# A change to a kernel

A Trainium2 kernel in raw Bass. Each change is traced through the code before it is run; then its result is given, and at the end why.

## The inputs

From the reference program:

~~~python
kernel_name = 'mk_flamingo_gated_d2_seqx_r8_c0b0f7'
~~~

The reference program's inputs, by name, type and shape:

~~~text
x: float32 [64, 64, 256]
ctx_512: float32 [64, 64, 64]
g_xattn: float32 [2]
g_ffn: float32 [2]
L0_ffn_gate_w: float32 [64, 256]
L0_ffn_gu_w: float32 [64, 128, 256]
L0_ffn_dp_w: float32 [64, 256, 64]
L0_ffn_sh_gate_w: float32 [64, 256]
L0_ffn_sh_up_w: float32 [64, 256]
L0_ffn_sh_down_w: float32 [256, 64]
L0_ffn_sh_gate1_w: float32 [1, 256]
L1_xattn_Wc: float32 [256, 256]
L1_xattn_bc: float32 [256]
L1_ffn_w_fc: float32 [1024, 256]
L1_ffn_w_proj: float32 [256, 1024]
~~~

## The kernel

This version passes the check below. Parts that the changes do not touch are left out, as marked.

~~~python
# ... lines 1 to 3 stand in the diff
ALU = mybir.AluOpType
ACT = mybir.ActivationFunctionType
AX = mybir.AxisListType
F32 = mybir.dt.float32
F16 = mybir.dt.float16
BF16 = mybir.dt.bfloat16
RMAX = bass.bass_isa.ReduceOp.max
P = 128
B, S, H = 64, 64, 256
C = 64
NT = B * S // P
G = 4
E, I = 64, 64
NPAIR = E // 2
CH = 512
NCH = B * S // CH
TPC = CH // P
KT = H // P
FF = 1024
NF = FF // P
NWB = 4
PW = KT * 2 * P + H
# ... lines 26 to 32 left out
def const_columns():
    at, out = 0, {}
    for name, width in (("ident", P), ("mask0", 8), ("mask1", 4), ("neg0", 8), ("neg1", 4),
# ... lines 36 to 39 left out
def const_table():
# ... lines 41 to 43 left out
    def put(name, block):
        a, w = cols[name]
        t[:, a:a + w] = block.reshape(P, w)
    put("ident", np.eye(P))
    for layer, (nk, d) in enumerate(LAYERS):
        k = np.arange(nk)[None, :]
        put(f"mask{layer}", (r % C) // d == k)
        put(f"neg{layer}", np.where(r < C, r // d == k, -1.0 * (r - C == k)))
        pair = np.arange(nk // 2)[None, :, None]
        head = 2 * pair + (r[:, :, None] >= S)
# ... lines 54 to 59 stand in the diff
    eng.sem_inc(side, 1)
def inside(t):
    return not known(t) or 0 <= t < NT
def past(t, n):
    return not known(t) or t >= n
def sweep(eng, step, last):
    for t in range(-3, 4):
        step(t, t % 2)
    with eng.Fori(4, NT - 5, 2) as t:
        step(t, 0)
# ... lines 70 to 85 left out
def flamingo_block(nc, x_in, ctx, ctxT, gates, consts, wpairs, wsmall, wshdown, wc_in, bc_in, wfc_in, wproj_in, out):
# ... lines 87 to 89 left out
    x = sb("x", [P, NT, H])
    cst = sb("cst", [P, CW])
    region = sb("region", [P, NPAIR * PW * 2], F16)
    WH = region[:, 0:NPAIR * PW].rearrange("p (n w) -> p n w", w=PW)
    WL = region[:, NPAIR * PW:2 * NPAIR * PW].rearrange("p (n w) -> p n w", w=PW)
# ... lines 95 to 103 left out
    shd_h = sb("shd_h", [I, H], F16)
    shd_l = sb("shd_l", [I, H], F16)
# ... lines 106 to 113 left out
    def carve(shape, dt=F32):
        n = int(np.prod(shape))
        size = 4 if dt == F32 else 2
        a = used[0]
        used[0] += -(-n * size // 64) * 16
        assert used[0] <= arena_bytes // 4, used[0] * 4
        v = arena[:, a:a + -(-n * size // 4)]
        if dt != F32:
            v = v.bitcast(dt)
        if len(shape) == 2:
            v = v.rearrange("p (a b) -> p a b", b=shape[1])
        if len(shape) == 3:
            v = v.rearrange("p (a b c) -> p a b c", b=shape[1], c=shape[2])
        if len(shape) == 4:
            v = v.rearrange("p (a b c d) -> p a b c d", b=shape[1], c=shape[2], d=shape[3])
        return v
    W0 = C + 8
    XG = [carve([G, C + W0]) for _ in range(2)]
    Q1 = [carve([G, P], F16) for _ in range(2)]
    Q2 = [carve([G, P], F16) for _ in range(2)]
    KD1 = [carve([2, 8 * S], F16) for _ in range(2)]
    KD2 = [carve([2, 8 * S], F16) for _ in range(2)]
    VD = [carve([2, 4 * W0]) for _ in range(2)]
    EX = [carve([512]) for _ in range(4)]
    PVS = carve([G, P])
    RC = carve([G, 8])
    ON = [carve([H]) for _ in range(2)]
    ont_at = used[0]
    stage = [carve([PW]) for _ in range(2)]
    used[0] = ont_at
# ... lines 144 to 156 stand in the diff
    IL = [carve([CH], F16) for _ in range(3)]
# ... lines 158 to 163 stand in the diff
    YO = [carve([H]) for _ in range(TPC)]
    CX = [arena[:, n * 2 * CH:(n + 1) * 2 * CH] for n in range(2)]
    UX = [arena[:, n * 2 * CH:(n + 1) * 2 * CH] for n in range(2, 4)]
    fr = region[:, :].bitcast(F32)
    XF = fr[:, 0:KT * NT * P].rearrange("p (k n) -> p k n", k=KT)
    WF = fr[:, 8192:8192 + KT * FF]
    WP = fr[:, 10240:10240 + NF * H]
    wc = fr[:, 22528:23040].rearrange("p (k h) -> p k h", k=KT)
    bc, bcg = fr[:, 23040:23296], fr[:, 23296:23552]
# ... lines 173 to 176 left out
    WP8 = hb[:, 10240:10240 + NF * H].rearrange("p (f h) -> p f h", f=NF)
    H8 = [hb[:, 12288 + 4096 * n:12288 + 4096 * (n + 1)].rearrange("p (f t) -> p f t", f=NF) for n in range(2)]
    bank = [nc.alloc_psum_tensor(f"bank{n}", [P, 512], F32) for n in range(8)]
# ... lines 180 to 182 left out
    ident = cv("ident")
# ... lines 184 to 186 left out
    d_x, d_kt, d_ctx = ([sem(f"{n}{part}") for part in range(2)] for n in ("d_x", "d_kt", "d_ctx"))
    FIRST = ((0, 8), (8, B))
    d_wsm, d_wf, d_wp = (sem(n) for n in ("d_wsm", "d_wf", "d_wp"))
    stored = [sem(f"stored{i}") for i in range(TPC)]
# ... lines 191 to 194 left out
    lnames = ("stats", "mv", "ve", "rs", "twice", "out")
# ... lines 196 to 201 left out
    KF = region[:, NPAIR * PW * 2 - 2 * B * S:].bitcast(F32)
    smf = region[:, NPAIR * PW * 2 - 2 * B * S - 2 * (KT * SMW + H):NPAIR * PW * 2 - 2 * B * S].bitcast(F32)
    STAT_BASE = [0, NT, 2 * NT, 0]
    LNS = [LNA, LNA, LNA, LND]
    xv = x_in.rearrange("(n p) h -> p n h", p=P)
    ov = out.rearrange("(n p) h -> p n h", p=P)
    def tile_x(t):
        return x[:, bass.ds(t, 1), :].rearrange("p a h -> p (a h)") if not known(t) else x[:, t, :]
    def attention_shape(layer):
# ... lines 211 to 217 stand in the diff
    ST = NPAIR + 1
    fnames = ("tp_ready", "xf_ready", "am_done", "amx", "ams", "abs_ready", "c_done", "u_done", "x8_ready",
              "wam", "wamx", "was", "wabs", "wc_done", "wu_done", "w8_ready", "hm_done", "hmx",
              "hr", "fs", "h_ready", "r_ready", "hs_ready", "hc_done", "hu_done", "h8_ready", "y_ready", "y_done")
    F = {n: sem("f_" + n) for n in fnames}
    with nc.Block() as block:
        @block.sync
        def _(sp):
            sp.dma_start(cst[:, :], consts).then_inc(d_small, 16)
            sp.dma_start(x[:, 0:4, :], xv[:, 0:4, :]).then_inc(d_x[0], 16)
            for n, g in enumerate(gates):
                sp.dma_start(gate[:, 2 * n:2 * n + 2], g.rearrange("(a d) -> a d", a=1).to_broadcast([P, 2])).then_inc(d_small, 16)
            for part, (b0, b1) in enumerate(FIRST):
                for half in range(2):
                    sp.dma_start(KF[half * C:(half + 1) * C, b0 * S:b1 * S], ctxT[:, b0 * S:b1 * S]).then_inc(d_kt[part], 16)
                for half in range(2):
                    sp.dma_start(V[half * S:(half + 1) * S, b0:b1, :], ctx[b0:b1].rearrange("b t c -> t b c")).then_inc(d_ctx[part], 16)
            sp.dma_start(x[:, 4:NT, :], xv[:, 4:NT, :]).then_inc(d_x[1], 16)
            sp.dma_start(smf[:, 0:KT * SMW], wsmall).then_inc(d_wsm, 16)
            sp.dma_start(smf[0:I, KT * SMW:KT * SMW + H], wshdown).then_inc(d_wsm, 16)
# ... lines 238 to 249 left out
            def route(c):
                sp.wait_ge(M["wts_ready"], (c + 1) * TPC)
                stand_alone(sp, side_s)
                sp.dma_start(routing[bass.ds(c, 1)].rearrange("a e t -> (a e) t"), WNT[0:E, :]).then_inc(routed, 16)
                sp.wait_ge(routed, 16 * (c + 1))
                stand_alone(sp, side_s)
            def spread(c, back, ahead):
                for s in range(NPAIR):
# ... lines 258 to 260 left out
                    for half in range(2):
                        sp.dma_start(WB[s % NWB][half * I:(half + 1) * I, :],
                                     routing[bass.ds(c, 1), 2 * s + half, :].to_broadcast([I, CH])).then_inc(d_wb[s % NWB], 16)
                if ahead:
                    route(c + 1)
            route(0)
# ... lines 267 to 269 left out
            sp.dma_start(bc, bc_in.rearrange("(a d) -> a d", a=1).to_broadcast([P, H])).then_inc(d_late, 16)
            sp.dma_start(WF, wfc_in).then_inc(d_wf, 16)
            sp.dma_start(WP, wproj_in).then_inc(d_wp, 16)
            with sp.Fori(0, NCH) as c:
                for i in range(TPC):
                    sp.wait_ge(F["y_done"], c * TPC + i + 1)
                    stand_alone(sp, side_s)
                    sp.dma_start(ov[:, bass.ds(c * TPC + i, 1), :].rearrange("p a h -> p (a h)"), YO[i]).then_inc(stored[i], 16)
            for i in range(TPC):
                sp.wait_ge(stored[i], 16 * NCH)
        @block.gpsimd
        def _(pool):
# ... lines 282 to 286 left out
            def rstd(t, j, layer):
                n, l = STAT_BASE[layer] + t + 1, LNS[layer]
                pool.wait_ge(l["mv"], n)
                pool.tensor_tensor(ve[:, j, :], mv[:, j, 1:2], epsilon[:, :], ALU.add).then_inc(l["ve"], 1)
                pool.wait_ge(l["ve"], n)
                pool.tensor_tensor(rs[:, j, :], ve[:, j, :], neghalf[:, :], ALU.pow).then_inc(l["rs"], 1)
            def attention(layer, a):
                nk, d, npair, w, _, _ = attention_shape(layer)
                mask, neg = cv(f"mask{layer}"), cv(f"neg{layer}")
# ... lines 296 to 304 left out
                def diagonal(t, dst, keys, m, done):
                    for b in range(2):
                        pool.tensor_tensor(dst[:, b, 0:nk * S].rearrange("p (k t) -> p k t", k=nk),
                                           keys[:, bass.ds(t * 2 + b, 1), :].to_broadcast([P, nk, S]),
                                           m.unsqueeze(2).to_broadcast([P, nk, S]), ALU.mult).then_inc(done, 1)
                def step(t, j):
# ... lines 311 to 313 left out
                    if inside(t + 2):
                        if past(t, 0):
# ... lines 316 to 319 left out
                        diagonal(t + 2, KD1[j], KH, mask, a["kd_ready"])
                    if layer == 1 and inside(t - 2):
                        rstd(t - 2, 2 + j, 3)
                    if inside(t + 3):
                        rstd(t + 3, 1 - j, 0 if layer == 0 else 2)
                    if inside(t + 2):
                        diagonal(t + 2, KD2[j], KL, neg, a["kl_ready"])
                    if layer == 1 and inside(t):
                        pool.wait_ge(LNA["out"], STAT_BASE[2] + t + 1)
                        pool.tensor_tensor(tile_x(t), tile_x(t), bcg, ALU.add).then_inc(a["bias_in"], 1)
                    if inside(t + 2):
                        if past(t, 0):
                            pool.wait_ge(a["pv_ready"], t + 1)
                        for b in range(2):
                            pool.tensor_tensor(VD[j][:, b, 0:npair * w].rearrange("p (n w) -> p n w", w=w)[:, :, 0:C],
                                               V[:, bass.ds((t + 2) * 2 + b, 1), :].to_broadcast([P, npair, C]),
                                               vmask.rearrange("p (n c) -> p n c", c=C), ALU.mult).then_inc(a["vd_ready"], 1)
                sweep(pool, step, LAST[layer])
            attention(0, A[0])
            def low(n, s):
# ... lines 340 to 346 stand in the diff
                    if ahead and s % 8 == 0 and s < NPAIR:
                        i = s // 8
                        rstd((c + 1) * TPC + i, i % 2, 1)
            chunks(pool, chunk)
            attention(1, A[1])
            pool.wait_ge(F["am_done"], NT + 1)
            pool.partition_all_reduce(FS[:, 3:4], FS[:, 0:1], P, RMAX).then_inc(F["amx"], 1)
            def rounded_x(c, j):
                pool.wait_ge(F["u_done"], c + 1)
# ... lines 356 to 360 left out
            def rounded(c, j):
                if past(c, 2):
                    pool.wait_ge(F["y_ready"], (c - 1) * TPC)
# ... lines 364 to 368 left out
        def _(act):
            act.wait_ge(d_small, 16 * 3)
            act.activation(tg[:, :], gate[:, :], ACT.Tanh).then_inc(tanh_done, 1)
            for part, (b0, b1) in enumerate(FIRST):
                act.wait_ge(d_kt[part], 32)
                act.copy(KH[:, b0:b1, :].rearrange("p b t -> p (b t)"), KF[:, b0 * S:b1 * S]).then_inc(kt_hi, 1)
            def attention(layer, a):
                nk, d, npair, w, nmx, nsc = attention_shape(layer)
                def exps(t, j, u):
                    n = t * 2 * nsc + u
                    back = 4 // (2 * nsc)
                    if past(t, back):
                        act.wait_ge(a["pv_ready"], t - back + 1)
                    act.wait_ge(a["sc_ready"], n + 1)
                    act.activation(EX[(u + (0 if nsc == 2 else 2 * j)) % 4], bank[4 + u % 2][:, :], ACT.Exp,
                                   scale=d ** -0.5).then_inc(a["ex_ready"], 1)
                def step(t, j):
# ... lines 386 to 395 left out
                    if layer == 0 and inside(t):
                        act.wait_ge(d_w, 16 * (t + 1))
                        act.copy(WH[:, bass.ds(t, 1), :].rearrange("p a w -> p (a w)"), stage[j]).then_inc(whi_done, 1)
# ... lines 399 to 401 left out
                    if inside(t + 2):
                        if past(t, 0):
                            act.wait_ge(a["sc_ready"], (t + 1) * 2 * nsc)
                        act.wait_ge(a["t1_ready"], t + 3)
                        act.copy(Q1[j], bank[0][:, :].rearrange("p (g s) -> p g s", g=G)).then_inc(a["q_hi"], 1)
                    if layer == 1 and inside(t - 1):
                        act.wait_ge(a["ont_ready"], t)
                        act.copy(ONT[1 - j], bank[7][:, 0:H].rearrange("p (k t) -> p k t", k=KT)).then_inc(a["onts_ready"], 1)
                    if inside(t + 1):
                        act.wait_ge(a["t2_ready"], t + 2)
                        act.copy(Q2[1 - j][0:w], bank[1][0:w, :].rearrange("p (g s) -> p g s", g=G)).then_inc(a["q2_ready"], 1)
                    if inside(t):
                        act.wait_ge(a["pv_ready"], t + 1)
                        if past(t, 1):
                            act.wait_ge(a["ot_ready"], t)
                        act.copy(PVS[0:w].rearrange("p g (b s) -> p g b s", b=2),
                                 bank[6][0:w, :].rearrange("p (b g s) -> p g b s", b=2, g=G)).then_inc(a["pvs_ready"], 1)
                    if layer == 1 and inside(t - 3):
                        act.wait_ge(F["tp_ready"], t - 2)
# ... lines 421 to 446 stand in the diff
                    rows = P if s < NPAIR else I
                    act.wait_ge(M["g_ready"], base + s + 1)
                    if back or s >= 2:
                        act.wait_ge(M["in_ready"], base + max(s - 1, 0))
                    act.activation(SL[s % 2][0:rows, :], bank[s % 2][0:rows, :], ACT.Silu).then_inc(M["sl_ready"], 1)
                def high(s):
                    rows = P if s < NPAIR else I
                    act.wait_ge(M["in_ready"], base + s + 1)
                    if back or s >= 3:
                        act.wait_ge(M["dn_done"], base + s - 2)
                    act.copy(IH[s % 3][0:rows, :], IN[s % 2][0:rows, :]).then_inc(M["ih_ready"], 1)
                for s in range(ST):
                    if s == NPAIR:
                        act.wait_ge(M["z_ready"], c + 1)
                        act.activation(SG[0:I, :], bank[4][0:I, :], ACT.Sigmoid).then_inc(M["sg_ready"], 1)
                    silu(s)
                    if s >= 1:
                        high(s - 1)
# ... lines 465 to 475 stand in the diff
                    act.wait_ge(M["ft_ready"], c * TPC)
                for k in range(KT):
                    act.mul(DT[:, k, :], bank[5 + k][:, :], tg[:, 2:3]).then_inc(M["dt_ready"], 1)
            chunks(act, chunk)
            attention(1, A[1])
            act.wait_ge(F["ams"], 4)
            act.wait_ge(F["xf_ready"], NT)
            def magnitudes(c, j):
                if past(c, 2):
# ... lines 485 to 489 left out
            def squares(c, j):
                def square(f):
                    n = c * NF + f
                    act.wait_ge(F["r_ready"], n + 1)
                    if past(c, 1) or f >= 4:
                        act.wait_ge(F["hu_done"], n - 3)
                    act.activation(HS[f % 4], R[f % 4], ACT.Square).then_inc(F["hs_ready"], 1)
                for f in range(NF):
                    if past(c, 1) or f >= 4:
# ... lines 499 to 506 left out
        def _(dve):
            def low_keys(part):
                b0, b1 = FIRST[part]
                dve.wait_ge(kt_hi, part + 1)
                dve.tensor_tensor(KL[0:C, b0:b1, :].rearrange("p b t -> p (b t)"), KF[0:C, b0 * S:b1 * S],
                                  KH[0:C, b0:b1, :].rearrange("p b t -> p (b t)"), ALU.subtract).then_inc(kv_ready, 1)
            def small_halves():
                dve.wait_ge(d_wsm, 32)
                dve.tensor_copy(small_h[:, :, :].rearrange("p k w -> p (k w)"), smf[:, 0:KT * SMW]).then_inc(sm_hi, 1)
                dve.tensor_copy(shd_h[:, :], smf[0:I, KT * SMW:KT * SMW + H]).then_inc(sm_hi, 1)
# ... lines 517 to 519 left out
                dve.tensor_tensor(shd_l[:, :], smf[0:I, KT * SMW:KT * SMW + H], shd_h[:, :], ALU.subtract).then_inc(sm_ready, 1)
            def stats(t, j, layer):
                n, l = STAT_BASE[layer] + t + 1, LNS[layer]
                dve.bn_stats(st[:, j, :], tile_x(t)).then_inc(l["stats"], 1)
                dve.wait_ge(l["stats"], n)
                stand_alone(dve, side_v)
                dve.bn_aggr(mv[:, j, :], st[:, j, :]).then_inc(l["mv"], 1)
            def norm(t, j, layer, dst, src):
                l = LNS[layer]
                dve.wait_ge(l["rs"], STAT_BASE[layer] + t + 1)
                for d in dst[:-1]:
                    dve.tensor_scalar(d, src, mv[:, j, 0:1], rs[:, j, :], ALU.subtract, ALU.mult).then_inc(l["twice"], 1)
                dve.tensor_scalar(dst[-1], src, mv[:, j, 0:1], rs[:, j, :], ALU.subtract, ALU.mult).then_inc(l["out"], 1)
            def biggest(dst, src, done):
                dve.tensor_reduce(dst, src, AX.X, ALU.max, apply_absolute_value=True).then_inc(done, 1)
            def weight_scales(t):
# ... lines 536 to 540 left out
                else:
                    dve.wait_ge(F["wamx"], 1)
                    dve.tensor_scalar(FS[:, 9:11], FS[:, 4:6], 1.0 / FP8_MAX, 1e-6, ALU.mult, ALU.max).then_inc(F["was"], 1)
                    dve.wait_ge(F["was"], 1)
                    dve.reciprocal(FS[:, 12:14], FS[:, 9:11]).then_inc(F["was"], 1)
                    dve.wait_ge(F["was"], 2)
                    dve.tensor_scalar(FS[:, 18:20], FS[:, 12:14], GRID, None, ALU.mult).then_inc(F["was"], 1)
            def quantise(src, inv, cc, uu, n, kind):
# ... lines 549 to 551 left out
                dve.scalar_tensor_tensor(uu, src, inv, cc, ALU.mult, ALU.add).then_inc(F[kind + "u_done"], 1)
            def attention(layer, a):
# ... lines 554 to 559 left out
                else:
                    dve.wait_ge(M["ft_done"], NT)
                    dve.wait_ge(d_late, 16 * 2)
                    dve.tensor_scalar(bcg, bc, tg[:, 1:2], None, ALU.mult).then_inc(bcg_done, 1)
# ... lines 564 to 566 left out
                def maxima(t, j, u):
                    n = t * nmx + u + 1
                    dve.wait_ge(a["mx_ready"], n)
                    dve.tensor_reduce(XG[j][:, u * gpu:(u + 1) * gpu, 2 * C:C + w],
                                      bank[2 + u % 2][:, :].rearrange("p (g k t) -> p g k t", g=gpu, t=S),
                                      AX.X, ALU.max).then_inc(a["mx_done"], 1)
                def step(t, j):
# ... lines 574 to 578 left out
                    if inside(t - 1):
                        o = bank[7][:, 0:G * w].rearrange("p (g w) -> p g w", g=G)
                        dve.wait_ge(a["ot_ready"], t)
                        dve.reciprocal(RC[:, :, 0:nk], o[:, :, C:w]).then_inc(a["rc_done"], 1)
                        dve.wait_ge(a["rc_done"], t)
                        if layer == 1 and past(t, 3):
                            dve.wait_ge(a["ont_ready"], t - 2)
                        dve.tensor_tensor(heads(ON[1 - j]), o[:, :, 0:C].rearrange("p g (k d) -> p g k d", d=d),
                                          RC[:, :, 0:nk].unsqueeze(3).to_broadcast([P, G, nk, d]), ALU.mult).then_inc(a["on_ready"], 1)
# ... lines 588 to 590 left out
                    if layer == 1 and inside(t - 2):
                        dve.wait_ge(a["x_done"], t - 1)
                        stand_alone(dve, side_v)
                        stats(t - 2, 2 + j, 3)
                    if inside(t + 3):
# ... lines 596 to 599 left out
                        stats(t + 3, 1 - j, ln)
                    if inside(t - 1) and layer == 0:
                        dve.wait_ge(a["on_ready"], t)
                        dve.scalar_tensor_tensor(tile_x(t - 1), ON[1 - j], tg[:, 0:1], tile_x(t - 1), ALU.mult, ALU.add).then_inc(a["x_done"], 1)
# ... lines 604 to 611 left out
                    if inside(t + 3):
                        if past(t, -1):
                            dve.wait_ge(a["t2_ready"], t + 2)
                        norm(t + 3, 1 - j, ln, [XG[1 - j][:, :, r * C:(r + 1) * C].rearrange("p g (k d) -> p g k d", d=d) for r in range(2)],
                             heads(tile_x(t + 3)))
                    if layer == 1 and inside(t - 2):
                        if past(t, 4):
                            dve.wait_ge(F["tp_ready"], t - 3)
                        norm(t - 2, 2 + j, 3, [XD[j]], tile_x(t - 2))
                        dve.wait_ge(LND["out"], t - 1)
                        dve.tensor_reduce(AM[:, bass.ds(t - 2, 1)], XD[j], AX.X, ALU.max, apply_absolute_value=True).then_inc(F["am_done"], 1)
                    if inside(t - 1) and layer == 1:
                        dve.wait_ge(a["y_ready"], t)
                        dve.wait_ge(a["bias_in"], t)
                        dve.scalar_tensor_tensor(tile_x(t - 1), bank[1][:, 0:H], tg[:, 1:2], tile_x(t - 1), ALU.mult, ALU.add).then_inc(a["x_done"], 1)
                    if layer == 1 and known(t) and 0 <= t < 4:
                        src = (WF, WP)[t // 2][:, (t % 2) * 2 * CH:(t % 2 + 1) * 2 * CH]
                        dst = (WF8, WP8)[t // 2].rearrange("p k f -> p (k f)")[:, (t % 2) * 2 * CH:(t % 2 + 1) * 2 * CH]
                        quantise(src, FS[:, 12 + t // 2:13 + t // 2], CW8[t % 2], UW8[t % 2], t, "w")
                        dve.wait_ge(F["wu_done"], t + 1)
                        dve.tensor_tensor(dst, UW8[t % 2], CW8[t % 2], ALU.subtract).then_inc(F["w8_ready"], 1)
                    if layer == 0 and known(t) and t == 0:
                        low_keys(1)
                        small_halves()
                sweep(dve, step, LAST[layer])
# ... lines 637 to 685 stand in the diff
                dve.tensor_tensor(tile_x(t), tile_x(t), bank[7][:, 0:H], ALU.add).then_inc(M["ft_done"], 1)
            def chunk(c, back, ahead):
                base = c * ST
                for s in range(ST):
                    rows = P if s < NPAIR else I
                    dve.wait_ge(M["sl_ready"], base + s + 1)
                    dve.wait_ge(M["u_ready"], base + s + 1)
                    dve.tensor_tensor(SL[s % 2][0:rows, :], bank[2 + s % 2][0:rows, :], SL[s % 2][0:rows, :],
                                      ALU.mult).then_inc(M["ut_done"], 1)
                    dve.wait_ge(M["ut_done"], base + s + 1)
                    if back or s >= 2:
                        dve.wait_ge(M["il_ready"], base + max(s - 1, 0))
                    if s < NPAIR:
                        dve.wait_ge(d_wb[s % NWB], 32 * (c * (NPAIR // NWB) + s // NWB + 1))
                        w = WB[s % NWB]
                    else:
                        dve.wait_ge(M["sg_ready"], c + 1)
                        w = SG[0:I, :]
                    dve.tensor_tensor(IN[s % 2][0:rows, :], SL[s % 2][0:rows, :], w, ALU.mult).then_inc(M["in_ready"], 1)
                    i, at = s // 8, s % 8
                    if back and at == 1 and s < NPAIR:
                        hand_back((c - 1) * TPC + i)
# ... lines 708 to 714 stand in the diff
            for i in range(TPC):
                hand_back((NCH - 1) * TPC + i)
            attention(1, A[1])
            dve.wait_ge(F["am_done"], NT)
            biggest(FS[:, 0:1], AM[:, :], F["am_done"])
            dve.wait_ge(F["amx"], 1)
            dve.tensor_scalar(FS[:, 8:9], FS[:, 3:4], 1.0 / FP8_MAX, 1e-6, ALU.mult, ALU.max).then_inc(F["ams"], 1)
            dve.wait_ge(F["ams"], 1)
            dve.reciprocal(FS[:, 11:12], FS[:, 8:9]).then_inc(F["ams"], 1)
            dve.wait_ge(F["ams"], 2)
            dve.tensor_scalar(FS[:, 17:18], FS[:, 11:12], GRID, None, ALU.mult).then_inc(F["ams"], 1)
            dve.tensor_tensor(FS[:, 16:17], FS[:, 8:9], FS[:, 9:10], ALU.mult).then_inc(F["ams"], 1)
            dve.wait_ge(F["ams"], 4)
            def round_x(c, j):
                both = lambda ap: ap.rearrange("p (k t) -> p k t", k=KT)
                if past(c, 2):
                    dve.wait_ge(F["x8_ready"], c - 1)
                quantise(XF[:, :, bass.ds(c * CH, CH)], FS[:, 11:12], both(CX[j]), both(UX[j]), c, "")
            def first_pass(c, j):
                if not known(c) or c + 1 < NCH:
                    round_x(c + 1, 1 - j)
                for f in range(NF):
                    dve.wait_ge(F["h_ready"], c * NF + f + 1)
                    dve.tensor_reduce(HM[:, bass.ds(c * NF + f, 1)], bank[f % 4][:, :], AX.X, ALU.max).then_inc(F["hm_done"], 1)
# ... lines 739 to 741 left out
            dve.tensor_reduce(FS[:, 6:7], HM[:, :], AX.X, ALU.max).then_inc(F["hr"], 1)
            dve.wait_ge(F["hmx"], 1)
            dve.tensor_scalar(FS[:, 20:21], FS[:, 7:8], 0.0, FS[:, 16:17], ALU.max, ALU.mult).then_inc(F["ams"], 1)
            dve.wait_ge(F["ams"], 5)
            dve.tensor_tensor(FS[:, 21:22], FS[:, 20:21], FS[:, 20:21], ALU.mult).then_inc(F["ams"], 1)
            dve.wait_ge(F["ams"], 6)
            dve.tensor_scalar(FS[:, 20:21], FS[:, 21:22], 1.0 / FP8_MAX, 1e-6, ALU.mult, ALU.max).then_inc(F["ams"], 1)
            dve.wait_ge(F["ams"], 7)
            dve.reciprocal(FS[:, 21:22], FS[:, 20:21]).then_inc(F["ams"], 1)
            dve.tensor_scalar(FS[:, 23:24], FS[:, 20:21], FS[:, 10:11], tg[:, 3:4], ALU.mult, ALU.mult).then_inc(F["ams"], 1)
            dve.wait_ge(F["ams"], 9)
            dve.tensor_scalar(FS[:, 22:23], FS[:, 21:22], GRID, None, ALU.mult).then_inc(F["fs"], 1)
            dve.wait_ge(F["fs"], 1)
            def rounding(c, j):
                for f in range(NF):
                    n = c * NF + f
                    dve.wait_ge(F["hs_ready"], n + 1)
                    if past(c, 1) or f >= 4:
                        dve.wait_ge(F["h8_ready"], n - 3)
                    dve.tensor_scalar(CC[f % 4], HS[f % 4], FS[:, 22:23], FLOOR, ALU.mult, ALU.max).then_inc(F["hc_done"], 1)
                    dve.wait_ge(F["hc_done"], n + 1)
                    dve.scalar_tensor_tensor(UU[f % 4], HS[f % 4], FS[:, 21:22], CC[f % 4],
                                             ALU.mult, ALU.add).then_inc(F["hu_done"], 1)
                if past(c, 1):
                    finish(c - 1)
            def finish(c):
                for i in range(TPC):
                    n = c * TPC + i
                    dve.wait_ge(F["y_ready"], n + 1)
                    if past(c, 1):
                        dve.wait_ge(stored[i], 16 * c)
                    dve.scalar_tensor_tensor(YO[i], bank[4 + i][:, 0:H], FS[:, 23:24], tile_x(n), ALU.mult, ALU.add).then_inc(F["y_done"], 1)
# ... lines 774 to 776 left out
        def _(pe):
            def attention(layer, a):
# ... lines 779 to 785 left out
                def maxima(t, j, u):
                    n = t * nmx + u
                    if past(t, 1) or u >= 2:
                        pe.wait_ge(a["mx_done"], n - 1)
                    for g in range(gpu):
                        for b in range(2):
                            mm = pe.matmul(bank[2 + u % 2][b * S:(b + 1) * S, g * nk * S:(g + 1) * nk * S],
                                           Q1[j][:, u * gpu + g, b * S:(b + 1) * S], KD1[j][:, b, 0:nk * S],
                                           start=True, stop=True)
                    mm.then_inc(a["mx_ready"], 1)
                def scores(t, j, u):
                    n = t * 2 * nsc + u
                    if past(t, 1) or u >= 2:
                        pe.wait_ge(a["ex_ready"], n - 1)
                    b, first = u // nsc, 2 * (u % nsc)
                    for p in range(2):
# ... lines 802 to 804 left out
                        mm = pe.matmul(o, KD2[j][0:w, b, kc], Q2[j][0:w, :, b * S:(b + 1) * S], start=False, stop=True)
                    mm.then_inc(a["sc_ready"], 1)
                def values(t, j, b):
                    if b == 0:
                        pe.wait_ge(a["vd_ready"], 2 * t + 2)
                        if past(t, 1):
                            pe.wait_ge(a["pvs_ready"], t)
                    pe.wait_ge(a["ex_ready"], t * 2 * nsc + (b + 1) * nsc)
                    for p in range(npair):
                        e = EX[(b * nsc + p // 2 + (0 if nsc == 2 else 2 * j)) % 4]
                        mm = pe.matmul(bank[6][0:w, b * 256:(b + 1) * 256], VD[j][:, b, p * w:(p + 1) * w],
                                       e[:, (p % 2) * 256:(p % 2 + 1) * 256], start=(p == 0), stop=(p == npair - 1))
                    if b == 1:
                        mm.then_inc(a["pv_ready"], 1)
                def step(t, j):
# ... lines 820 to 829 left out
                    if inside(t - 1):
                        pe.wait_ge(a["pvs_ready"], t)
                        if past(t, 2):
# ... lines 833 to 835 left out
                        for g in range(G):
                            mm = pe.transpose(bank[7][:, g * w:(g + 1) * w],
                                              PVS[0:w, g, :], ident[0:w, 0:w])
                        mm.then_inc(a["ot_ready"], 1)
# ... lines 840 to 845 left out
                    if inside(t + 2):
                        pe.wait_ge(LNA["out"], ln + t + 3)
                        if past(t, -1):
                            pe.wait_ge(a["q_ready"], t + 2)
                        if layer == 1 and past(t, 4):
                            pe.wait_ge(F["xf_ready"], t - 3)
                        for g in range(G):
                            mm = pe.transpose(bank[0][:, g * P:(g + 1) * P],
                                              XG[j][:, g, 0:2 * C], ident)
                        mm.then_inc(a["t1_ready"], 1)
                    if inside(t):
                        values(t, j, 0)
                    if inside(t - 1) and layer == 1:
                        pe.wait_ge(a["on_ready"], t)
                        for k in range(KT):
                            mm = pe.transpose(bank[7][:, k * P:(k + 1) * P], ON[1 - j][:, k * P:(k + 1) * P], ident)
                        mm.then_inc(a["ont_ready"], 1)
                    if inside(t + 1):
                        pe.wait_ge(a["mx_done"], (t + 2) * nmx)
                        if past(t, 0):
                            pe.wait_ge(a["q2_ready"], t + 1)
                        if layer == 1 and past(t, 2):
                            pe.wait_ge(a["x_done"], t - 1)
                        for g in range(G):
                            mm = pe.transpose(bank[1][0:w, g * P:(g + 1) * P], XG[1 - j][:, g, C:C + w], ident)
                        mm.then_inc(a["t2_ready"], 1)
                    if inside(t):
                        values(t, j, 1)
                    if inside(t - 1) and layer == 1:
                        pe.wait_ge(a["onts_ready"], t)
                        pe.wait_ge(a["q2_ready"], min(t + 2, NT) if known(t) else t + 2)
                        for k in range(KT):
                            mm = pe.matmul(bank[1][:, 0:H], ONT[1 - j][:, k, :], wc[:, k, :], start=(k == 0), stop=(k == KT - 1))
                        mm.then_inc(a["y_ready"], 1)
                    if layer == 1 and inside(t - 3):
                        pe.wait_ge(LND["out"], t - 2)
                        pe.wait_ge(a["q_ready"], min(t + 3, NT) if known(t) else t + 3)
                        if past(t, 4):
                            pe.wait_ge(F["xf_ready"], t - 3)
                        for k in range(KT):
                            mm = pe.transpose(bank[0][:, k * P:(k + 1) * P], XD[1 - j][:, k * P:(k + 1) * P], ident)
                        mm.then_inc(F["tp_ready"], 1)
                if layer == 1:
                    pe.wait_ge(d_late, 16 * 2)
# ... lines 890 to 922 stand in the diff
                def into(o, wh, wl, m0, rows):
                    n = 0
                    for k in range(KT):
                        for ww, xx in ((wh, XCH), (wl, XCH), (wh, XCL)):
                            mm = pe.matmul(o, ww(k), xx[:, k, :], start=(n == 0), stop=(n == 3 * KT - 1))
                            n += 1
                    return mm
                def gate_up(s):
                    if back or s >= 2:
                        pe.wait_ge(M["sl_ready"], base + max(s - 1, 0))
                    rows = P if s < NPAIR else I
                    for part, (b, done) in enumerate(((bank[s % 2], "g_ready"), (bank[2 + s % 2], "u_ready"))):
                        if part and (back or s >= 2):
                            pe.wait_ge(M["ut_done"], base + max(s - 1, 0))
                        if s < NPAIR:
                            cc = lambda k: slice((2 * k + part) * P, (2 * k + part + 1) * P)
                            mm = into(b[:, :], lambda k: WH[:, s, cc(k)], lambda k: WL[:, s, cc(k)], 0, rows)
                        else:
                            cc = slice(E * (part + 1), E * (part + 2))
                            mm = into(b[0:I, :], lambda k: small_h[:, k, cc], lambda k: small_l[:, k, cc], 0, rows)
                        mm.then_inc(M[done], 1)
                        if part == 0 and s == NPAIR:
                            if back:
                                pe.wait_ge(M["sg_ready"], c)
                            z = slice(3 * E, 4 * E)
                            into(bank[4][0:I, :], lambda k: small_h[:, k, z], lambda k: small_l[:, k, z], 0, I).then_inc(M["z_ready"], 1)
                def down(s):
# ... lines 950 to 953 left out
                    for k in range(KT):
# ... lines 955 to 957 left out
                        for n, (ww, ii) in enumerate(((wh, IH), (wl, IH), (wh, IL))):
                            mm = pe.matmul(bank[5 + k][:, :], ww[:, hc], ii[s % 3][0:rows, :],
                                           start=(s == 0 and n == 0), stop=(s == ST - 1 and n == 2))
                    mm.then_inc(M["dn_done"], 1)
                def turn_back(t, i):
                    if i == 0:
                        pe.wait_ge(M["dt_ready"], KT * c)
                    for k in range(KT):
                        mm = pe.transpose(bank[7][:, k * P:(k + 1) * P], DT[:, k, i * P:(i + 1) * P], ident)
                    mm.then_inc(M["ft_ready"], 1)
                for s in range(ST):
                    gate_up(s)
                    if s >= 2:
                        down(s - 2)
                    if s == NPAIR:
                        break
                    i = s // 8
                    if back and s % 8 == 0:
                        t = (c - 1) * TPC + i
                        if ahead or i == 0:
                            pe.wait_ge(M["wts_ready"], (c + 1) * TPC + i)
                        else:
# ... lines 980 to 986 stand in the diff
                            else:
                                turn(lambda: pe.wait_ge(M["wts_ready"], TPC + i))
                        if s % 8 == 4:
                            logits()
                        if s % 8 == 6:
                            weights()
                down(ST - 2)
                down(ST - 1)
            chunks(pe, chunk)
            for i in range(TPC):
                t = (NCH - 1) * TPC + i
                pe.wait_ge(M["ft_done"], t)
                pe.wait_ge(M["dt_ready"], KT * NCH)
                for k in range(KT):
                    mm = pe.transpose(bank[7][:, k * P:(k + 1) * P], DT[:, k, i * P:(i + 1) * P], ident)
                mm.then_inc(M["ft_ready"], 1)
            attention(1, A[1])
            pe.wait_ge(F["w8_ready"], 4)
            def hidden(c, f, free):
                if past(c, 1) or f >= 4:
                    pe.wait_ge(free, c * NF + f - 3)
                for k in range(KT):
                    mm = pe.matmul(bank[f % 4][:, :], WF8[:, k, f * P:(f + 1) * P], X8[:, k, bass.ds(c * CH, CH)],
                                   start=(k == 0), stop=(k == KT - 1))
                mm.then_inc(F["h_ready"], 1)
# ... lines 1012 to 1015 left out
            def project(c, j):
                pe.wait_ge(F["h8_ready"], (c + 1) * NF)
                for i in range(TPC):
                    if past(c, 1):
                        pe.wait_ge(F["y_done"], c * TPC + i - 3)
                    for f in range(NF):
                        mm = pe.matmul(bank[4 + i][:, 0:H], H8[j][:, f, i * P:(i + 1) * P], WP8[:, f, :], start=(f == 0), stop=(f == NF - 1))
                    mm.then_inc(F["y_ready"], 1)
            def second_pass(c, j):
                for f in range(NF):
                    hidden(c, f, F["r_ready"])
                if past(c, 1):
# ... lines 1028 to 1032 left out
def kernel(**inputs):
    import concourse.bacc as bacc
    from concourse.bass_utils import run_bass_kernel_spmd as run
# ... lines 1036 to 1040 left out
    dp = a["L0_ffn_dp_w"].reshape(NPAIR, 2, H, I).transpose(1, 3, 0, 2).reshape(P, NPAIR, H)
    small = np.concatenate([by_k(a["L0_ffn_gate_w"]), by_k(a["L0_ffn_sh_gate_w"]), by_k(a["L0_ffn_sh_up_w"]),
                            by_k(np.broadcast_to(a["L0_ffn_sh_gate1_w"], (E, H)))], axis=2)
    arrays = {
        "x": a["x"].reshape(B * S, H),
# ... lines 1046 to 1056 left out
        "wproj": a["L1_ffn_w_proj"].T.reshape(NF, P, H).transpose(1, 0, 2).reshape(P, NF * H),
# ... lines 1058 to 1064 left out
    out = nc.dram_tensor("out", (B * S, H), F32, kind="ExternalOutput").ap()
# ... lines 1066 to 1068 left out
    return r.results[0]["out"].reshape(B, S, H)
~~~

## The check

Each version is built for the chip and then run in the instruction-level simulator with its race detector on. The run must end, and the outputs must be finite and agree with the reference within bounds. A version can fail by a data race, a semaphore race, a deadlock, NaN or inf, wrong values, a read of memory that it has not written, or a refusal by the build. The simulator fills memory that was never written with NaN and refuses most reads of bytes that still belong to an earlier tile.

## Change 1, to the kernel above

~~~diff
--- before.py
+++ after.py
@@ -1,3 +1,4 @@
+from collections import namedtuple
 import numpy as np
 import concourse.bass as bass
 from concourse import mybir
@@ -54,6 +55,7 @@
         put(f"vmask{layer}", np.arange(C)[None, None, :] // d == head)
         put(f"ones{layer}", np.arange(nk)[None, None, :] == head)
     return t
+Router = namedtuple("Router", "xn lg mr exl mk wu wd v8 nv su ri")
 def known(t):
     return isinstance(t, int)
 def stand_alone(eng, side):
@@ -144,13 +146,10 @@
     ONT = [carve([KT, P]) for _ in range(2)]
     XD = [carve([H]) for _ in range(2)]
     used[0] = 0
-    XN = carve([H])
     XNH, XNL = carve([KT, CH], F16), carve([KT, CH], F16)
     XCH, XCL = carve([KT, CH], F16), carve([KT, CH], F16)
     WNT = carve([CH])
-    LG, MR, EXL, MK, WU = carve([E]), carve([E]), carve([E]), carve([E]), carve([E])
-    WD = carve([2, E])
-    V8, NV, SU, RI = carve([8]), carve([1]), carve([1]), carve([1])
+    LOOP = Router(*(carve([n]) for n in (H, E, E, E, E, E, 2 * E, 8, 1, 1, 1)))
     SL = [carve([CH]) for _ in range(2)]
     IN = [carve([CH]) for _ in range(2)]
     IH = [carve([CH], F16) for _ in range(3)]
@@ -158,6 +157,8 @@
     SG = carve([CH])
     DT = carve([KT, CH])
     WB = [carve([CH]) for _ in range(NWB)]
+    FIRSTS = [Router((SL + IN)[i][:, 0:H], *(WB[i][:, n * E:(n + 1) * E] for n in range(5)), WB[i][:, 5 * E:7 * E],
+                     *(WB[i][:, 7 * E + a:7 * E + z] for a, z in ((0, 8), (8, 9), (9, 10), (10, 11)))) for i in range(TPC)]
     routing = nc.dram_tensor("routing", (NCH, E, CH), F32, kind="Internal").ap()
     used[0] = 0
     R, HS, CC, UU = ([carve([CH]) for _ in range(4)] for _ in range(4))
@@ -211,7 +212,7 @@
         nk, d = LAYERS[layer]
         return nk, d, nk // 2, C + nk, G * nk * S // 512, nk // 4
     mnames = ("tp_ready", "xt_hi", "xt_ready", "lg_ready", "lg_done", "v8_done", "mr_done", "nv_done", "ex_done", "mk_done",
-              "wu_done", "ri_done", "wd_done", "wt_ready", "wts_ready", "turned",
+              "wu_done", "su_done", "ri_done", "wd_done", "wt_ready", "wts_ready", "turned",
               "g_ready", "u_ready", "sl_ready", "ut_done", "in_ready", "ih_ready", "il_ready", "dn_done",
               "z_ready", "sg_ready", "dt_ready", "ft_ready", "ft_done")
     M = {n: sem("m_" + n) for n in mnames}
@@ -340,7 +341,7 @@
                 pool.wait_ge(M["ih_ready"], n)
                 pool.tensor_tensor(IL[s % 3], IN[s % 2], IH[s % 3], ALU.subtract).then_inc(M["il_ready"], 1)
             for t in range(TPC):
-                rstd(t, t % 2, 1)
+                rstd(t, t, 1)
             def chunk(c, back, ahead):
                 for s in range(ST):
                     low(c * ST + s + 1, s)
@@ -421,26 +422,27 @@
                         act.copy(XF[:, :, bass.ds((t - 3) * P, P)], bank[0][:, 0:H].rearrange("p (k t) -> p k t", k=KT)).then_inc(F["xf_ready"], 1)
                 sweep(act, step, LAST[layer])
             attention(0, A[0])
-            def prep(t, i):
+            def prep(t, i, r, bk):
                 cols_i = slice(i * P, (i + 1) * P)
                 def turn():
                     act.wait_ge(M["tp_ready"], t + 1)
-                    act.copy(XNH[:, :, cols_i], bank[7][:, 0:H].rearrange("p (k t) -> p k t", k=KT)).then_inc(M["xt_hi"], 1)
+                    act.copy(XNH[:, :, cols_i], bk[:, 0:H].rearrange("p (k t) -> p k t", k=KT)).then_inc(M["xt_hi"], 1)
                 def exp():
                     act.wait_ge(M["nv_done"], t + 1)
-                    act.activation(EXL, LG, ACT.Exp, bias=NV).then_inc(M["ex_done"], 1)
+                    act.activation(r.exl, r.lg, ACT.Exp, bias=r.nv).then_inc(M["ex_done"], 1)
                 def weights(before):
                     act.wait_ge(M["wt_ready"], t + 1)
                     if i == 0 and not (known(before) and before == 0):
                         act.wait_ge(routed, 16 * before)
-                    act.copy(WNT[0:E, cols_i], bank[7][0:E, 0:P]).then_inc(M["wts_ready"], 1)
+                    act.copy(WNT[0:E, cols_i], bk[0:E, 0:P]).then_inc(M["wts_ready"], 1)
                 return turn, exp, weights
             act.wait_ge(A[0]["x_done"], NT)
             for t in range(TPC):
-                turn, exp, weights = prep(t, t)
-                turn()
-                exp()
-                weights(0)
+                prep(t, t, FIRSTS[t], bank[t])[0]()
+            for t in range(TPC):
+                prep(t, t, FIRSTS[t], bank[t])[1]()
+            for t in range(TPC):
+                prep(t, t, FIRSTS[t], bank[t])[2](0)
             def chunk(c, back, ahead):
                 base = c * ST
                 def silu(s):
@@ -465,11 +467,11 @@
                     i, at = s // 8, s % 8
                     if ahead:
                         if at == 3:
-                            prep((c + 1) * TPC + i, i)[0]()
+                            prep((c + 1) * TPC + i, i, LOOP, bank[7])[0]()
                         if at == 5:
-                            prep((c + 1) * TPC + i, i)[1]()
+                            prep((c + 1) * TPC + i, i, LOOP, bank[7])[1]()
                         if at == 7:
-                            prep((c + 1) * TPC + i, i)[2](c + 1)
+                            prep((c + 1) * TPC + i, i, LOOP, bank[7])[2](c + 1)
                 high(ST - 1)
                 act.wait_ge(M["dn_done"], (c + 1) * ST)
                 if back:
@@ -637,49 +639,58 @@
             attention(0, A[0])
             dve.wait_ge(A[0]["x_done"], NT)
             dve.wait_ge(wlo_done, NPAIR)
-            def prep(t, i):
+            def prep(t, i, slot, r, bk):
                 cols_i = slice(i * P, (i + 1) * P)
                 def measure():
-                    stats(t, i % 2, 1)
+                    stats(t, slot, 1)
                 def normalise():
-                    if past(t, 1):
+                    if past(t, TPC):
                         dve.wait_ge(M["tp_ready"], t)
-                    norm(t, i % 2, 1, [XN], tile_x(t))
+                    norm(t, slot, 1, [r.xn], tile_x(t))
                 def turn():
                     dve.wait_ge(M["xt_hi"], t + 1)
-                    dve.tensor_tensor(XNL[:, :, cols_i], bank[7][:, 0:H].rearrange("p (k t) -> p k t", k=KT),
+                    dve.tensor_tensor(XNL[:, :, cols_i], bk[:, 0:H].rearrange("p (k t) -> p k t", k=KT),
                                       XNH[:, :, cols_i], ALU.subtract).then_inc(M["xt_ready"], 1)
-                def route():
+                def take():
                     dve.wait_ge(M["lg_ready"], t + 1)
-                    dve.tensor_copy(LG, bank[7][:, 0:E]).then_inc(M["lg_done"], 1)
+                    dve.tensor_copy(r.lg, bk[:, 0:E]).then_inc(M["lg_done"], 1)
+                def top():
                     dve.wait_ge(M["lg_done"], t + 1)
                     stand_alone(dve, side_v)
-                    dve.max(V8, LG).then_inc(M["v8_done"], 1)
+                    dve.max(r.v8, r.lg).then_inc(M["v8_done"], 1)
+                def without_top():
                     dve.wait_ge(M["v8_done"], t + 1)
-                    dve.tensor_scalar(NV, V8[:, 0:1], -1.0, None, ALU.mult).then_inc(M["nv_done"], 1)
-                    dve.match_replace(MR, V8, LG, -3.0e38).then_inc(M["mr_done"], 1)
+                    dve.tensor_scalar(r.nv, r.v8[:, 0:1], -1.0, None, ALU.mult).then_inc(M["nv_done"], 1)
+                    dve.match_replace(r.mr, r.v8, r.lg, -3.0e38).then_inc(M["mr_done"], 1)
+                def mask():
                     dve.wait_ge(M["mr_done"], t + 1)
-                    dve.tensor_tensor(MK, MR, LG, ALU.not_equal).then_inc(M["mk_done"], 1)
-                def weigh():
+                    dve.tensor_tensor(r.mk, r.mr, r.lg, ALU.not_equal).then_inc(M["mk_done"], 1)
+                def masked():
                     dve.wait_ge(M["mk_done"], t + 1)
                     dve.wait_ge(M["ex_done"], t + 1)
-                    dve.tensor_tensor(WU, EXL, MK, ALU.mult).then_inc(M["wu_done"], 1)
-                    dve.wait_ge(M["wu_done"], 3 * t + 1)
-                    dve.tensor_reduce(SU, WU, AX.X, ALU.add).then_inc(M["wu_done"], 1)
-                    dve.wait_ge(M["wu_done"], 3 * t + 2)
-                    dve.reciprocal(RI, SU).then_inc(M["wu_done"], 1)
-                    dve.wait_ge(M["wu_done"], 3 * t + 3)
-                    dve.tensor_scalar(WD, WU.unsqueeze(1).to_broadcast([P, 2, E]), RI, None, ALU.mult).then_inc(M["wd_done"], 1)
-                return measure, normalise, turn, route, weigh
+                    dve.tensor_tensor(r.wu, r.exl, r.mk, ALU.mult).then_inc(M["wu_done"], 1)
+                def total():
+                    dve.wait_ge(M["wu_done"], t + 1)
+                    dve.tensor_reduce(r.su, r.wu, AX.X, ALU.add).then_inc(M["su_done"], 1)
+                def inverse():
+                    dve.wait_ge(M["su_done"], t + 1)
+                    dve.reciprocal(r.ri, r.su).then_inc(M["ri_done"], 1)
+                def divide():
+                    dve.wait_ge(M["ri_done"], t + 1)
+                    dve.tensor_scalar(r.wd.rearrange("p (a e) -> p a e", a=2), r.wu.unsqueeze(1).to_broadcast([P, 2, E]),
+                                      r.ri, None, ALU.mult).then_inc(M["wd_done"], 1)
+                return (measure,), (normalise,), (turn,), (take, top, without_top, mask), (masked, total, inverse, divide)
             def hand_over(c):
                 if not (known(c) and c == 0):
                     dve.wait_ge(M["u_ready"], c * ST)
                 dve.wait_ge(M["xt_ready"], (c + 1) * TPC)
                 dve.tensor_copy(XCH.rearrange("p k t -> p (k t)"), XNH.rearrange("p k t -> p (k t)")).then_inc(M["turned"], 1)
                 dve.tensor_copy(XCL.rearrange("p k t -> p (k t)"), XNL.rearrange("p k t -> p (k t)")).then_inc(M["turned"], 1)
-            for t in range(TPC):
-                for part in prep(t, t):
-                    part()
+            firsts = [prep(t, t, t, FIRSTS[t], bank[t]) for t in range(TPC)]
+            for part in range(5):
+                for n in range(len(firsts[0][part])):
+                    for t in range(TPC):
+                        firsts[t][part][n]()
             hand_over(0)
             def hand_back(t):
                 dve.wait_ge(M["ft_ready"], t + 1)
@@ -708,7 +719,8 @@
                     if ahead:
                         for part, place in enumerate((0, 1, 3, 4, 5)):
                             if at == place and s < NPAIR:
-                                prep((c + 1) * TPC + i, i)[part]()
+                                for do in prep((c + 1) * TPC + i, i, i % 2, LOOP, bank[7])[part]:
+                                    do()
                 if ahead:
                     hand_over(c + 1)
             chunks(dve, chunk)
@@ -890,33 +902,35 @@
                 pe.wait_ge(A[layer]["vd_set"], 4)
                 sweep(pe, step, LAST[layer])
             attention(0, A[0])
-            def prep(t, i):
+            def prep(t, i, r, bk):
                 def turn(after):
                     pe.wait_ge(LNA["out"], STAT_BASE[1] + t + 1)
                     after()
                     for k in range(KT):
-                        mm = pe.transpose(bank[7][:, k * P:(k + 1) * P], XN[:, k * P:(k + 1) * P], ident)
+                        mm = pe.transpose(bk[:, k * P:(k + 1) * P], r.xn[:, k * P:(k + 1) * P], ident)
                     mm.then_inc(M["tp_ready"], 1)
                 def logits():
                     pe.wait_ge(M["xt_ready"], t + 1)
                     n = 0
                     for k in range(KT):
                         for xx, ww in ((XNH, small_h), (XNH, small_l), (XNL, small_h)):
-                            mm = pe.matmul(bank[7][:, 0:E], xx[:, k, i * P:(i + 1) * P], ww[:, k, 0:E], start=(n == 0), stop=(n == 3 * KT - 1))
+                            mm = pe.matmul(bk[:, 0:E], xx[:, k, i * P:(i + 1) * P], ww[:, k, 0:E], start=(n == 0), stop=(n == 3 * KT - 1))
                             n += 1
                     mm.then_inc(M["lg_ready"], 1)
                 def weights():
                     pe.wait_ge(M["wd_done"], t + 1)
-                    pe.transpose(bank[7][:, 0:P], WD.rearrange("p a e -> p (a e)"), ident).then_inc(M["wt_ready"], 1)
+                    pe.transpose(bk[:, 0:P], r.wd, ident).then_inc(M["wt_ready"], 1)
                 return turn, logits, weights
             pe.wait_ge(A[0]["x_done"], NT)
             pe.wait_ge(sm_ready, 2)
             pe.wait_ge(wlo_done, NPAIR)
             for t in range(TPC):
-                turn, logits, weights = prep(t, t)
-                turn(lambda: pe.wait_ge(M["wts_ready"], t) if t else None)
-                logits()
-                weights()
+                prep(t, t, FIRSTS[t], bank[t])[0](lambda: None)
+            for t in range(TPC):
+                prep(t, t, FIRSTS[t], bank[t])[1]()
+            for t in range(TPC):
+                pe.wait_ge(M["lg_done"], t + 1)
+                prep(t, t, FIRSTS[t], bank[t])[2]()
             def chunk(c, back, ahead):
                 base = c * ST
                 pe.wait_ge(M["turned"], 2 * (c + 1))
@@ -980,7 +994,7 @@
                             pe.wait_ge(M["ft_done"], t)
                         turn_back(t, i)
                     if ahead:
-                        turn, logits, weights = prep((c + 1) * TPC + i, i)
+                        turn, logits, weights = prep((c + 1) * TPC + i, i, LOOP, bank[7])
                         if s % 8 == 2:
                             if back:
                                 turn(lambda: pe.wait_ge(M["ft_done"], (c - 1) * TPC + i + 1))
~~~

### Trace

1. Hunks in order.
 - Import of `namedtuple`; `Router` names eleven scratch fields.
 - Arena: `XN, LG, ... RI` become `LOOP`, eleven flat carves. `FIRSTS[i]` lays the same fields over `(SL + IN)[i][:, 0:H]` and `WB[i]`.
 - `su_done` joins `mnames`.
 - Pool: `rstd(t, t, 1)`, so slots 0 to 3 rather than `t % 2`.
 - ACT `prep` takes `r, bk`. The first four tiles use `bank[t]`, in three passes; the loop keeps `bank[7]`.
 - DVE `prep` takes `slot, r, bk`, returns tuples of small parts, and interleaves the first four tiles. `3 * t + n` counts on `wu_done` become one each on `wu_done`, `su_done`, `ri_done`.
 - The DVE chunk loops over the parts.
 - PE `prep` takes `r, bk`; three passes; the `wts_ready` wait between first tiles is gone, and a `lg_done` wait is added.
 - PE chunk passes `LOOP, bank[7]`.

2. Shapes of the new views. `WB[i]` has 512 columns. The fields end at 7*64 + 11 = 459, so they fit. `xn` takes 256 of 512 columns. `SL + IN` holds four entries for TPC = 512/128 = 4. `wd` is flat [P, 128]; `divide` rearranges it to 2 x 64 and the transpose takes it flat. `nv` is [P, 1], legal as bias. `FIRSTS` stands after `WB` and `SL`. These close.

3. Slots 0 to 3 of `mv`, `ve`, `rs`, `st`: does slot 3 exist? Layer 1 already calls `rstd(t - 2, 2 + j, 3)` and `stats(t - 2, 2 + j, 3)` with j = 1, so slot 3 is there. The chunk uses `i % 2` on both pool and DVE. `rs` slot 0 is rewritten for tile 4 only after DVE's `stats(4, 0, 1)`, which DVE issues after the first norms; pool waits on `mv`. Closed.

4. Semaphore counts. DVE passes run t = 0..3 per small part, so `lg_done`, `v8_done`, `mk_done`, `wu_done`, `su_done`, `ri_done`, `wd_done` each reach t+1 in tile order. For t = 4 in the loop, `wu_done` wait is 5, matching one increment per tile. `normalise` at t = 4 waits `tp_ready >= 4`; that counts the four first transposes. For t = 5 it waits 5, meaning `LOOP.xn` of tile 4 is read. These agree.

5. Deadlock over the new order? PE pass 1 waits `LNA["out"]` for tile t; DVE's normalise pass gives it once pool's `rs` arrives, and pool walks tiles 0..3 on `mv` from the measure pass. ACT pass 1 waits `tp_ready`, DVE turn waits `xt_hi`, PE logits wait `xt_ready`, DVE take waits `lg_ready`, ACT exp waits `nv_done`, DVE masked waits `ex_done`, PE weights wait `wd_done`, ACT weights wait `wt_ready`. Every wait points to an earlier pass, so no cycle.

6. Within one first bank, tile 0 in bank 0: transpose of `xn` is read by ACT, then by DVE (`xt_hi` waited), then overwritten by logits (`xt_ready` waited), read by DVE take, overwritten by the weight transpose (`lg_done` waited), read by ACT into `WNT`. Ordered so far. Leftovers from attention in banks 0 to 3 are covered: PE waits `A[0]["x_done"]` at NT, and the last `x_done` follows the q, score and value chains.

7. The scratch in `SL`, `IN`, `WB`. Does a chunk buffer get written while a first tile still reads it? ACT's first `silu` write to `SL[0]` waits `g_ready` 1, from a PE matmul after the first transposes. `IN` is written by DVE after `sl_ready`. The `WB` DMAs come after `route(0)`, whose `sp.wait_ge(M["wts_ready"], (c + 1) * TPC)` waits for 4; that implies all four `wt_ready`, hence `wd` read. The lines before the `WB` DMA are left out, but this closes it. Over the attention buffers: DVE's `x_done` and `wlo_done` waits precede its first writes.

8. What became of the last reader of banks 0 to 3? ACT's last pass runs `act.copy(WNT[0:E, cols_i], bk[0:E, 0:P])` with `bk = bank[t]`, after `wt_ready >= t + 1`. The next writer of those banks is `chunk(0)` on PE. Its first instruction is `pe.wait_ge(M["turned"], 2 * (c + 1))`, that is 2. Then `gate_up(0)`: `back` is false for chunk 0 and s = 0, so `if back or s >= 2` skips `sl_ready`, and the same test skips `ut_done`. It writes `bank[0][:, :]`, then `bank[2][:, :]`; `gate_up(1)` writes banks 1 and 3, again without waits.

9. Does `turned` carry the ACT copies? `hand_over(0)` on DVE waits `xt_ready >= 4` and follows `divide`, which waits for `ri_done` and, further back, `ex_done`. `ex_done` is from ACT's second pass; the `WNT` copies are in the third. No DVE line waits on `wts_ready`. DVE may even run `hand_over(0)` while PE does the weight transposes.

10. Any other path from the copies to PE? `wts_ready` is waited by SP in `route(0)`, and by PE only at s % 8 == 2 through `turn(lambda: pe.wait_ge(M["wts_ready"], TPC + i))`, where s = 2 comes after `gate_up(0)`, `gate_up(1)` and `gate_up(2)`. PE's own transposes precede the matmuls, but that orders the transpose write, not ACT's read of it. In the old code the copy read `bank[7]`, which `gate_up` does not touch, so nothing was needed.

11. Concretely for tile 3: PE finishes the transpose into bank 3 and raises `wt_ready` to 4; ACT then starts reading `bank[3][0:64, 0:128]`, while PE, with `turned` at 2, starts matmuls into `bank[0]`, `bank[2]` and later `bank[1]`, `bank[3]`. ACT's copies of tiles 0 to 2 could also still be queued. The write covers all 128 partitions, so the same bytes and quadrants are met. The Trainium skill's PSUM page says that a TensorE write and a ScalarE access to one bank and quadrant must be kept apart by a semaphore, as the hardware does not arbitrate. No such semaphore exists here.

12. Remaining places: the loop keeps `bank[7]`, whose copy is covered for later tiles by the `wts_ready` and `ft_done` waits printed. `logits` on PE in the loop waits `xt_ready`. Nothing worse appears.

13. Weighing: shapes, counts, scratch reuse and pass order hold. The read of `bank[t]` by ACT's `WNT` copy against `gate_up` of chunk 0 has no ordering in the printed lines, which cover the whole path. Even if timing usually lets the copy of bank 0 finish first, the pair is unordered for a race detector. The forecast is a data race on PSUM banks 0 to 3.

Verdict before the run: it fails with a data race (chance of passing: 6 in 100).

### Result

The version failed with a data race.

~~~text
PsumBankConflict: PSUM bank conflict (core 0): PE WRITE(bank0) and the earlier Activation READ(bank0) both use PSUM bank 0, partitions 0-31, and nothing orders them: the earlier instruction is Activation instruction #268 and engine PE is only synchronized with Activation instructions through #267.
Prior Instruction I-2168 : ACT TensorCopy wait:S[m_wt_ready]>=1 out=[dt.float32@arena_set+2048:[[10624, 64], [1, 128]]] in=[dt.float32@bank0_set:[[512, 64], [1, 128]]]  update:S[m_wts_ready]++1
Current Instruction I-6898 :  PE Matmult wait:S[m_turned]>=2 out=[dt.float32@bank0_set:[[512, 128], [1, 512]]] in=[dt.float16@arena_set+2048:[[21248, 128], [1, 512]], dt.float16@region_set:[[49152, 128], [1, 128]]] start_tensor_calc=True stop_tensor_calc=False tile_size=(128, 128) tile_position=(0, 0) 
~~~

## Trying a fix

Steps 8 to 11 found it: Activation #268 is the first `WNT` copy, reading bank0 after `m_wt_ready` 1; `PE WRITE(bank0)` waits only for `m_turned` 2, leaving PE synchronized through #267. PE needs `wts_ready` at `TPC`, covering banks 0 to 3.

~~~diff
--- before.py
+++ after.py
@@ -932,4 +932,5 @@
                 pe.wait_ge(M["lg_done"], t + 1)
                 prep(t, t, FIRSTS[t], bank[t])[2]()
+            pe.wait_ge(M["wts_ready"], TPC)
             def chunk(c, back, ahead):
                 base = c * ST
~~~

The four `WNT` copies are the first four increments of `wts_ready`, made in order by ACT, so a wait for 4 puts every first-tile read before `gate_up` of chunk 0. All four weight transposes are issued before the wait and the copies need only `wt_ready`, so no cycle arises. Later increments follow the counted ones on ACT. The remaining risk is a second fault in the scratch laid over `SL`, `IN` and `WB`, whose printed chains appear closed. Chance of passing: 88 in 100.

The patched version passed the check.

The run confirms that the wait for 4 on `wts_ready` removes the reported conflict and that no second fault shows in the check; the patched version was not run on a chip. It cures the fault. All four copies finish before `gate_up(0)`, though banks 0 and 2 need only the first three, so the overlap with the copy from bank 3 is given up. The change stays whole, and the printed code shows no other place to mend.

## Why change 1 failed

The Trainium skill's PSUM page gives the rule: a TensorE write and a ScalarE read of one bank and quadrant need a semaphore between them. Before the change the first tiles' copies read `bank[7]`, which `gate_up` does not write, so chunk 0 could start without that wait. On a chip an actual overlap would raise `PSUM_COLLISION` and return wrong data to the reader, by the same page; whether this timing overlaps is not run.

The trace in hindsight. The forecast of the trace was right, and steps 8 to 10 decided it.

Step 10 is false where it says that `wts_ready` is waited "by PE only at s % 8 == 2": PE also has `pe.wait_ge(M["wts_ready"], (c + 1) * TPC + i)` under `if back and s % 8 == 0`. That wait needs `back`, so it does not help chunk 0, and the finding stands.

Step 7 rested partly on left-out lines before the `WB` DMA. The patched version settles, for the checker, the scratch in `SL`, `IN` and `WB`, the slots 0 to 3 and the absence of a deadlock.

To carry over. When a change moves PSUM results to other banks, take the last reader of each new bank and find the wait by which that bank's next writer learns that the read is complete. A wait that carries an earlier step of the reader's engine does not cover a later one.
